# A change to a kernel

A Trainium2 kernel in raw Bass. Each change is traced through the code before it is run; then its result is given, and at the end why.

## The inputs

From the reference program:

~~~python
kernel_name = 'mk_decoder_postln_d2_seqx_r4_a55b09'
~~~

The reference program's inputs, by name, type and shape:

~~~text
x: float32 [4, 1024, 256]
ctx_1024: float32 [4, 77, 256]
L0_attn_rel_pos: float32 [1]
L0_attn_Wq: float32 [256, 256]
L0_attn_Wk: float32 [256, 256]
L0_attn_Wv: float32 [256, 256]
L0_attn_Wo: float32 [256, 256]
L0_xattn_W_out: float32 [256, 256]
L0_xattn_b_out: float32 [256]
L0_ffn_router_w: float32 [256, 64]
L0_ffn_router_b: float32 [64]
L0_ffn_w1: float32 [64, 256, 64]
L0_ffn_b1: float32 [64, 64]
L0_ffn_w2: float32 [64, 64, 256]
L0_ffn_b2: float32 [64, 256]
L0_ffn_sw1: float32 [2, 256, 512]
L0_ffn_sb1: float32 [2, 512]
L0_ffn_sw2: float32 [2, 512, 256]
L0_ffn_sb2: float32 [2, 256]
L1_attn_w_q: float32 [64, 256]
L1_attn_w_k: float32 [64, 256]
L1_attn_w_v: float32 [64, 256]
L1_attn_w_o: float32 [256, 64]
L1_attn_gate: float32 [1]
L1_attn_memory: float32 [64, 64]
L1_attn_memory_norm: float32 [64]
L1_xattn_W_q: float32 [256, 256]
L1_xattn_W_k: float32 [256, 256]
L1_xattn_W_v: float32 [256, 256]
L1_xattn_W_o: float32 [256, 256]
L1_xattn_b_o: float32 [256]
L1_ffn_router_w: float32 [8, 256]
L1_ffn_w_gate: float32 [8, 512, 256]
L1_ffn_w_up: float32 [8, 512, 256]
L1_ffn_w_down: float32 [8, 256, 512]
~~~

## The kernel

This version passes the check below. Parts that the changes do not touch are left out, as marked.

~~~python
from contextlib import ExitStack
import numpy as np
import concourse.bass as bass
from concourse import mybir
F32 = mybir.dt.float32
ALU = mybir.AluOpType
ACT = mybir.ActivationFunctionType
AX = mybir.AxisListType
P = 128
NB, SEQ, DM = 4, 1024, 256
NT = NB * SEQ
KC = DM // P
CTX = 77
XH, XD = 16, 16
# ... lines 15 to 17 left out
MEM = 64
STEPS = SEQ // P
LN_EPS = 1e-5
CLIP = 1e-6
# ... lines 22 to 38 left out
        for job, ring in jobs:
# ... lines 40 to 46 left out
class Shared:
    def __init__(self, nc, sems):
# ... lines 49 to 52 left out
        self.turned, self.ready = take(nc, sems, "turned"), take(nc, sems, "ready")
class Count:
    def __init__(self, sem):
        self.sem, self.n = sem, 0
# ... lines 57 to 131 left out
    for job in order:
# ... lines 133 to 144 left out
    for job in order:
        out.append(job)
        if job in behind:
# ... lines 148 to 161 left out
SEQUENCE1 = [
# ... lines 163 to 165 left out
    ("pv", 3, 3), ("q", 2, 1), ("x0t", 0, 0), ("x0t", 0, 1), ("mx", 2, 0), ("wout", 3, 0), ("mx", 2, 1), ("lqk", 0, 0),
    ("up", 1, 0), ("sig", 0, 0), ("mx", 2, 2), ("lv", 0, 0), ("ct", 1, 0), ("tri", 0, 0), ("tri", 0, 1), ("mx", 2, 3),
    ("wout", 3, 1),
]
def attention_phase(nc, sems, shared, layer, d, src, src_t, dst, dst_t, experts, prefetch, lists, slots, weights, page_ends,
                    spare=None, route=None, block=None,
                    over=(), kept=(), late_on_pool=None, late_on_vector=None, units=None):
    first = layer == 0
    order = with_units(steady(SEQUENCE0)) if first else with_late(steady(SEQUENCE1))
    prep_jobs = [] if first else [(("key", b, 0), "narrow") for b in range(NB)]
    plan = Banks(prep_jobs + bank_jobs(order), {"wide": ["w"], "narrow": [0, 1, 2, 3]}, shared.uses)
    score_scale = 1.0 if first else float(XD) ** -0.5
    E = experts
    R, K = (R0, K0) if first else (R1, K1)
    TS = NB * P
    with ExitStack() as ctx:
        def sb(name, shape, dt=F32):
            return ctx.enter_context(nc.sbuf_tensor(f"{name}_{layer}", shape, dt))
        def sem(name):
            return take(nc, sems, f"{name}_{layer}")
# ... lines 186 to 188 left out
        ident = sb("ident", [P, P])
        head_mask = sb("head_mask", [P, P // XD])
        mask2 = sb("mask2", [P, 2])
        sel_at = sb("sel_at", [P, 4])
        sel = sb("sel", [P, 4, CTX])
        causal = sb("causal", [P, P])
        keys = sb("keys", [P, NB, KC, 2 * CTX])
        vals = sb("vals", [CTX, NB, XH, 2 * XD])
        wout = sb("wout", [P, KC, DM])
        bout = sb("bout", [P, DM])
        router = sb("router", [P, KC, E])
# ... lines 200 to 216 left out
        ctx_t = pt[:, 0, 0:NB * KC * CTX].rearrange("p (b c k) -> p b c k", b=NB, c=KC)
# ... lines 218 to 225 left out
        before = sb("before", [P, P])
        ones_sq = sb("ones_sq", [P, P])
        ones_row = sb("ones_row", [P, E])
        pages_i = sb("pages_i", [P, 2, 2, E], mybir.dt.int32)
        pages = sb("pages", [P, 2, E])
        base = sb("base", [P, E])
# ... lines 232 to 236 left out
        counts = sb("counts", [P, NB + 1, E])
        place = sb("place", [P, NB, E])
        slot = sb("slot", [P, NB, K])
        if first:
            xt = units.sw2[:].rearrange("p (k c n) m -> p k c (n m)", k=2, c=KC)
            wqk = sb("wqk", [P, KC, 2 * DM])
            wv = sb("wv", [P, KC, DM])
            wo = sb("wo", [P, KC, DM])
            scale_qk = sb("scale_qk", [P, 4, P])
            decay_s = sb("decay_s", [P, 2])
            block_mask = sb("block_mask", [P, P])
            state_mask = sb("state_mask", [P, 2, 4, RD])
            router_b = sb("router_b", [P, E])
            b2 = sb("b2", [E, DM])
            sb2 = sb("sb2", [P, 2, DM])
            qk = units.sw1[:].rearrange("p c (a n) -> p (c a) n", a=2)
            v, kr = (units.sx[:, k].rearrange("p c (b n) -> p (c b) n", b=2) for k in range(2))
            prob = spare[:, 0:4096].rearrange("p (h n) -> p h n", h=2)
            z2 = [spare[:, n:n + 1024].rearrange("p (b n) -> p b n", b=NB) for n in (7168, 6144)] + z2
            zero = sb("zero", [P, DM])
            ctx_rows = prob[0:CTX, 0, 0:NB * DM].rearrange("k (b n) -> k b n", b=NB)
            total = sb("total", [P, NB, 2, RD])
            state = sb("state", [P, NB, 2, 4, RD])
            ot = sb("ot", [P, KC, TS])
            x2s = sb("x2s", [P, NB, DM])
            rest = sb("rest", [P, NB, E])
            turned, ratio = sb2[:].rearrange("p a n -> p (a n)"), rest[:].rearrange("p b e -> p (b e)")
            cw = sb("cw", [P, NB, E])
            cwt = sb("cwt", [E, TS])
            qt = x1t
        else:
            xt, qt = (units.sw2[:].rearrange("p (k c n) m -> p k c (n m)", k=2, c=KC)[:, k] for k in range(2))
            wlin = sb("wlin", [P, KC, 3, MEM])
            wo = sb("wo", [P, DM])
            wq = sb("wq", [P, KC, DM])
            wk = sb("wk", [P, KC, DM])
            wv = sb("wv", [P, KC, DM])
            memory = sb("memory", [P, MEM + 1])
            mem_norm = sb("mem_norm", [P, MEM])
            gate = sb("gate", [P, 1])
            mixw = sb("mixw", [P, 2])
            small = sb("small", [P, 4])
            iota = sb("iota", [P, E])
# ... lines 280 to 282 left out
            sigk = sb("sigk", [P, NB, MEM])
            v = sb("v", [P, NB, MEM + 1])
            tri = sb("tri", [P, 2, 2, P])
            state = sb("state", [P, 2, 2 * (MEM + 1)])
            den = sb("den", [P, 2, 3, 4])
            part = sb("part", [P, 2, 2, 2, MEM])
            comb = sb("comb", [P, NB, MEM])
            combt = sb("combt", [P, 2 * P])
            x2 = units.sw1[:].rearrange("p k (b n) -> p k b n", b=NB)
            top_u = sb("top_u", [P, NB, 8], mybir.dt.uint32)
            top_i = sb("top_i", [P, NB * K1])
            hot = sb("hot", [P, NB, K1, E])
# ... lines 295 to 300 stand in the diff
        xt_in = [sem(f"xt_in{k}") for k in range(2)] if first else None
        mv_done = [sem("mv1_done"), sem("mv2_done")]
        rstd = [sem("rstd1"), sem("rstd2")]
        x1_done = sem("x1_done")
        att_done = sem("att_done")
# ... lines 306 to 319 left out
        else:
            gate_exp = sem("gate_exp")
            sig_done = sem("sig_done")
            comb_done = sem("comb_done")
        def filled(eng, job):
            k, use = plan.place[job]
            eng.wait_ge(full[k], use + 1)
            return psum[k]
        def emptied(eng, job):
            k, use = plan.place[job]
            eng.wait_ge(free[k], use + 1)
        def empties(ins, job):
            ins.then_inc(free[plan.place[job][0]], 1)
        def col(t):
            return t.rearrange("(c p) n -> p c n", p=P)
        def blanks(i):
            most = [(NB * P * K0 * (n + 1) // R0 + E - 1) // CLEAR + 1 for n in range(STEPS)]
            return range(most[i - 1] if i else 0, most[i])
        def clearing(n):
# ... lines 339 to 363 stand in the diff
            for of_before, count in over:
                eng.wait_ge(of_before, count)
        @block.sync
        def _(sp):
# ... lines 368 to 373 left out
            def load_t(i):
                span = slice(i * P, (i + 1) * P)
                if first:
                    for b in range(NB):
# ... lines 378 to 385 stand in the diff
            load_t(1)
            prefetch(sp, 0)
            if first:
                sp.wait_ge(pool_ready, 3)
            out_rows = dst.rearrange("(b s) n -> s b n", b=NB)
            for n in range(STEPS + 3 if first else 0):
                for k, at in clearing(n):
                    sp.dma_start(lists[at * CLEAR * R0:(at + 1) * CLEAR * R0, :].rearrange("(p t) n -> p t n", p=P),
                                 zero[:].unsqueeze(1).broadcast_to([P, CLEAR * R0 // P, DM])).then_inc(blank[k], 16)
# ... lines 395 to 400 left out
                if 0 < n and n + 1 < STEPS:
                    filled(sp, ("x1t", n - 1, 0))
                    filled(sp, ("x1t", n - 1, 1))
# ... lines 404 to 412 left out
                if n + 2 < STEPS:
                    filled(sp, ("v", n, 1))
                    filled(sp, ("qk", n, 3))
                    load_t(n + 2)
                if n == STEPS - 1:
                    filled(sp, ("v", n, 1))
                    filled(sp, ("qk", n, 3))
                    sp.dma_start(units.sw2[:], d["sw2"].rearrange("e (c p) n -> p (e c) n", p=P)).then_inc(units.sw2_in, 16)
                    filled(sp, ("up", n, 0))
# ... lines 422 to 432 left out
            for n in range(0 if first else STEPS + 3):
# ... lines 434 to 438 left out
                if 2 <= n < STEPS:
                    filled(sp, ("x1t", n - 2, 0))
                    filled(sp, ("x1t", n - 2, 1))
# ... lines 442 to 453 left out
        def _(pool):
            step = Step(pool, shared.pool_step)
            def norm_scale(which, i):
                var, mean = mv[:, which, :, 1], mv[:, which, :, 0]
                pool.wait_ge(mv_done[which], 2 * (i + 1))
                step(nc.gpsimd.tensor_tensor(rs[:, which, 0], var, eps[:], ALU.add))
                nc.gpsimd.tensor_tensor(rs[:, which, 2], mean, minus[:], ALU.mult)
                step(nc.gpsimd.tensor_tensor(rs[:, which, 1], rs[:, which, 0], half[:], ALU.pow))
                nc.gpsimd.tensor_tensor(rs[:, which, 3], rs[:, which, 2], rs[:, which, 1], ALU.mult)\
# ... lines 463 to 467 left out
            nc.gpsimd.memset(half[:], -0.5)
            nc.gpsimd.memset(minus[:], -1.0)
            nc.gpsimd.memset(eps[:], LN_EPS).then_inc(pool_ready, 1)
            nc.gpsimd.memset(peak[:], 0.0).then_inc(pool_ready, 1)
# ... lines 472 to 478 stand in the diff
                    pool.wait_ge(pool_ready, POOL_READY - 1 + n)
            for stage, i, part_no in order:
                if stage == "late":
                    late_on_pool(pool, i)
                if stage == "ln1":
                    norm_scale(0, i)
                if stage == "ln1" and not first:
                    pool.wait_ge(x1_done, NB * (i + 1))
                    if i >= ahead:
                        emptied(pool, ("wout", i - ahead, 1))
                    nc.gpsimd.tensor_tensor(x1b[:, i % ahead], x[:, i % 2], bout[:].unsqueeze(1).broadcast_to([P, NB, DM]), ALU.add)\
# ... lines 490 to 511 left out
                                in_=x2[:, i % 2, b, :], in_offset=None).then_inc(scattered[i % 2], 16)
            if first:
                pool.wait_ge(blank[STEPS - 1], 16 * len(blanks(STEPS - 1)))
        @block.scalar
        def _(act):
# ... lines 517 to 524 stand in the diff
                pair = slice(2 * p, 2 * p + 2)
                if stage == "unit":
                    units.activate(nc, act, i, wide[:, 0])
                if stage in ("v", "kt"):
                    ps = filled(act, job)
                    move((v if stage == "v" else kr)[:, pair], ps[:].rearrange("p (b n) -> p b n", b=2), job)
                if stage == "mix":
                    ps = filled(act, job)
                    move(ot[:, :, p * 2 * P:(p + 1) * 2 * P], ps[:].rearrange("p (c n) -> p c n", c=KC), job)
                if stage in ("x0t", "x1t", "x2t"):
                    out = {"x0t": xt, "x1t": x1t, "x2t": x2t}[stage]
                    ps = filled(act, job)
# ... lines 537 to 540 left out
                if stage == "lqk":
                    if i:
                        act.wait_ge(sig_done, i)
                    ps = filled(act, job)
                    nc.scalar.activation(grow[:, 0], ps[:], ACT.Exp)
                    empties(nc.scalar.activation(grow[:, 1], ps[:], ACT.Relu), job)
                if stage == "lv":
                    move(vt[:], filled(act, job)[:, 0:2 * P], job)
                if stage == "kvt":
                    ps = filled(act, job)
                    nc.scalar.activation(sigk[:], ps[:, 0:NB * MEM].rearrange("p (b n) -> p b n", b=NB), ACT.Copy)
                    move(v[:, :, 0:MEM], ps[:, NB * MEM:].rearrange("p (b n) -> p b n", b=NB), job)
                if stage == "ct":
                    move(combt[:], filled(act, job)[:, 0:2 * P], job)
                if stage == "q":
                    move(qt[:, p], filled(act, job)[:], job)
                if stage == "mt":
                    move(peak_t[:], filled(act, job)[:], job)
                if stage == "sc":
                    ps = filled(act, job)
                    empties(nc.scalar.activation(pt[0:CTX, p % 2].rearrange("k (j n) -> k j n", j=4), ps[0:CTX],
# ... lines 562 to 565 left out
                if stage == "cwt":
                    ps = filled(act, job)
# ... lines 568 to 583 left out
        def _(dve):
            step = Step(dve, shared.dve_step)
            made = [0]
            def make(ins):
                made[0] += 1
                ins.then_inc(ready, 1)
                dve.wait_ge(ready, made[0])
            def norm_sums(which, job, z, residual):
                stage, i, p = job
                if first or stage == "wout":
# ... lines 594 to 598 left out
                ps = filled(dve, job)
                empties(nc.vector.tensor_tensor(z[:, of], ps[:].rearrange("p (b n) -> p b n", b=2), residual[:, of],
                                                ALU.add), job)
# ... lines 602 to 609 left out
            begin_here(dve)
            if first:
                nc.vector.memset(state[:], 0.0).then_inc(state_done, 1)
                make(nc.vector.memset(total[:], 0.0))
            else:
# ... lines 615 to 662 stand in the diff
                    dve.wait_ge(x1_done, NB * (i + 1))
                    nc.vector.tensor_tensor(x1b[:, i % ahead], x[:, i % 2], bout[:].unsqueeze(1).broadcast_to([P, NB, DM]),
                                            ALU.add).then_inc(x1b_done, 1)
                if stage == "qk":
                    ps = filled(dve, job)
                    empties(nc.vector.tensor_tensor(
                        qk[:, p].rearrange("p (b n) -> p b n", b=NB), ps[:].rearrange("p (b n) -> p b n", b=NB),
                        scale_qk[:, p].unsqueeze(1).broadcast_to([P, NB, P]), ALU.mult), job)
                if stage == "ret":
                    ps = filled(dve, job)
                    empties(nc.vector.tensor_tensor(
                        prob[:, p].rearrange("p (m n) -> p m n", n=P), ps[:].rearrange("p r (m n) -> p (r m) n", n=P),
                        causal[:].unsqueeze(1).broadcast_to([P, 16, P]), ALU.mult), job)
                if stage == "up" and first:
                    ps = filled(dve, job)
                    added = ps[:, 0:NB * 2 * RD].rearrange("p (b g n) -> p b g n", b=NB, g=2)
                    dve.wait_ge(state_done, i + 1)
                    for g in range(2):
                        ins = nc.vector.scalar_tensor_tensor(out=total[:, :, g], in0=total[:, :, g],
                                                             scalar=decay_s[:, g:g + 1], in1=added[:, :, g],
                                                             op0=ALU.mult, op1=ALU.add)
                    empties(ins, job)
                    emptied(dve, job)
                    for g in range(2):
                        ins = nc.vector.tensor_tensor(
                            state[:, :, g], total[:, :, g].unsqueeze(2).broadcast_to([P, NB, 4, RD]),
                            state_mask[:, g].unsqueeze(1).broadcast_to([P, NB, 4, RD]), ALU.mult)
                    ins.then_inc(state_done, 1)
                if stage == "sig":
                    emptied(dve, ("lqk", i, 0))
                    nc.vector.scalar_tensor_tensor(out=sig[:].rearrange("p a b n -> p (a b n)"), in0=grow[:, 0],
                                                   scalar=1.0, in1=grow[:, 1], op0=ALU.min, op1=ALU.add)\
                        .then_inc(sig_done, 1)
                if stage == "tri":
                    ps = filled(dve, job)
                    empties(nc.vector.tensor_tensor(tri[:, p], ps[:, 0:2 * P].rearrange("p (b n) -> p b n", b=2),
                                                    causal[:].unsqueeze(1).broadcast_to([P, 2, P]), ALU.mult), job)
                if stage == "num":
                    ps = filled(dve, job)
                    two = ps[:, 0:4 * (MEM + 1)].rearrange("p (b a n) -> p b a n", b=2, a=2)
                    four = [den[:, p, m].rearrange("p (b a) -> p b a", b=2) for m in range(3)]
                    step(nc.vector.tensor_scalar(four[0], two[:, :, :, MEM], CLIP, None, ALU.max))
                    step(nc.vector.reciprocal(den[:, p, 1], den[:, p, 0]))
                    step(nc.vector.tensor_tensor(four[2], four[1], mixw[:].unsqueeze(1).broadcast_to([P, 2, 2]),
                                                 ALU.mult))
                    for a in range(2):
                        ins = nc.vector.tensor_tensor(part[:, p, a], two[:, :, a, 0:MEM],
                                                      four[2][:, :, a].unsqueeze(2).broadcast_to([P, 2, MEM]), ALU.mult)
                    empties(ins, job)
                    emptied(dve, job)
                    nc.vector.tensor_tensor(comb[:, p:NB:2], part[:, p, 0], part[:, p, 1], ALU.add)\
                        .then_inc(comb_done, 1)
                if stage == "up" and not first:
                    ps = filled(dve, job)
                    if i:
                        emptied(dve, ("up", i - 1, 0))
                    empties(nc.vector.tensor_tensor(state[:, :, 0:MEM + 1], state[:, :, 0:MEM + 1],
                                                    ps[:, 0:2 * (MEM + 1)].rearrange("p (b n) -> p b n", b=2),
                                                    ALU.add), job)
                if stage == "wo":
                    dve.wait_ge(x_in[i % 2], 16 * (i // 2 + 1))
                    norm_sums(0, job, x[:, i % 2], x[:, i % 2])
                if stage == "wout":
                    dve.wait_ge(x1b_done, i + 1)
                    ago = 3 if first else 1
                    if i >= ago:
                        dve.wait_ge(x2_done, NB * (i + 1 - ago))
                        if first:
                            emptied(dve, ("b2", i - ago, 1))
                            filled(dve, ("x2t", i - ago, 1))
                            dve.wait_ge(scattered[i % 3], 16 * NB * K0 * (i // 3))
                    norm_sums(1, job, z2[i % ago], x1b[:, i % ahead])
                if stage == "mx":
                    ps = filled(dve, job)
                    if i == 0:
                        dve.wait_ge(pool_ready, 2)
                    empties(nc.vector.tensor_reduce(
                        peak[:, p].rearrange("p (j n) -> p j n", j=4)[:, :, 0:4],
                        ps[:, :, 0:4 * CTX].rearrange("p j (n k) -> p j n k", n=4), AX.X, ALU.max, negate=True), job)
                if stage == "pv":
                    ps = filled(dve, job)
                    empties(nc.vector.transpose(turned[:], ps[:]), job)
                    emptied(dve, job)
                    step(nc.vector.reciprocal(rden[:], turned[:].rearrange("p (g e) -> p g e", e=2 * XD)[:, :, XD]))
# ... lines 747 to 776 left out
                if stage == "top" and first:
# ... lines 778 to 781 left out
                    step(nc.vector.tensor_tensor(rest[:], chosen[:], ex[:], ALU.mult))
                    if i:
                        dve.wait_ge(sent_cw, 16 * i)
                    nc.vector.tensor_tensor(cw[:], rest[:], tsum[:, 1].unsqueeze(2).broadcast_to([P, NB, E]),
                                            ALU.mult).then_inc(cw_done, 1)
                    for b in range(NB):
                        ins = nc.vector.tensor_tensor(counts[:, b + 1], counts[:, b], chosen[:, b], ALU.add)
# ... lines 789 to 791 left out
                if stage == "top" and not first:
# ... lines 793 to 796 left out
                    step(nc.vector.tensor_tensor(hot[:].rearrange("p b k e -> p (b k) e"),
                                                 iota[:].unsqueeze(1).broadcast_to([P, NB * K1, E]),
                                                 top_i[:].unsqueeze(2).broadcast_to([P, NB * K1, E]), ALU.is_equal))
                    nc.vector.tensor_tensor(weights[:, :, i, :], top8[:, :, 0:K1],
                                            tsum[:, 1].unsqueeze(2).broadcast_to([P, NB, K1]), ALU.mult)
                    step(nc.vector.tensor_tensor(chosen[:], hot[:, :, 0], hot[:, :, 1], ALU.add))
                    for b in range(NB):
                        ins = nc.vector.tensor_tensor(counts[:, b + 1], counts[:, b], chosen[:, b], ALU.add)
# ... lines 805 to 807 left out
                if stage == "rank":
                    ps = filled(dve, job)
                    ranks = ps[:, 0:NB * E].rearrange("p (b e) -> p b e", b=NB)
                    ends = page_ends[:, i]
                    step(nc.vector.tensor_scalar(pages_i[:, 0], ps[:, NB * E:(NB + 2) * E]
                                                 .rearrange("p (a e) -> p a e", a=2), float(R - 1), None, ALU.add))
# ... lines 814 to 816 left out
                    nc.vector.tensor_scalar(book[:, 3], pages[:, 0], float(R), None, ALU.mult)
                    step(nc.vector.tensor_tensor(book[:, 0], pages[:, 1], pages[:, 0], ALU.subtract))
                    step(nc.vector.tensor_tensor_scan(ends, ones_row[:], book[:, 0],
                                                      page_ends[:, i - 1, E - 1:E] if i else 0.0, ALU.mult, ALU.add))
                    step(nc.vector.tensor_tensor(book[:, 1], ends, book[:, 0], ALU.subtract))
                    step(nc.vector.tensor_tensor(book[:, 1], book[:, 1], pages[:, 0], ALU.subtract))
                    step(nc.vector.scalar_tensor_tensor(out=book[:, 2], in0=book[:, 1], scalar=float(R),
                                                        in1=base[:], op0=ALU.mult, op1=ALU.subtract))
                    if first and i:
                        dve.wait_ge(sent_place, 16 * i)
                    nc.vector.tensor_tensor(place[:], ranks, base[:].unsqueeze(1).broadcast_to([P, NB, E]), ALU.add)
                    empties(nc.vector.tensor_tensor(late[:], ranks, book[:, 3].unsqueeze(1)
                                                    .broadcast_to([P, NB, E]), ALU.is_ge), job)
                    emptied(dve, job)
                    step(nc.vector.scalar_tensor_tensor(out=book[:, 1], in0=book[:, 0], scalar=0.0,
                                                        in1=book[:, 2], op0=ALU.is_gt, op1=ALU.mult))
                    step(nc.vector.tensor_tensor(base[:], base[:], book[:, 1], ALU.add))
                    step(nc.vector.tensor_tensor(late[:], late[:], book[:, 2].unsqueeze(1)
                                                 .broadcast_to([P, NB, E]), ALU.mult))
                    step(nc.vector.tensor_tensor(place[:], place[:], late[:], ALU.add))
                    if first:
                        step(nc.vector.tensor_tensor(place[:], place[:], chosen[:], ALU.mult))
# ... lines 839 to 841 left out
                    else:
                        step(nc.vector.tensor_tensor(placed[:], hot[:],
                                                     place[:].unsqueeze(2).broadcast_to([P, NB, K1, E]), ALU.mult))
                        step(nc.vector.tensor_reduce(slot[:], placed[:], AX.X, ALU.add))
                    nc.vector.tensor_copy(slots[:, :, i, :], slot[:]).then_inc(slot_done, 1)
                    if i + 1 < STEPS:
                        dve.wait_ge(mask_done, i + 1)
                        step(nc.vector.tensor_copy(counts[:, 0], counts[:, NB]))
                if stage == "b2":
                    ps = filled(dve, job)
# ... lines 852 to 854 left out
                    empties(nc.vector.tensor_tensor(x2s[:, pair], ps[:].rearrange("p (b n) -> p b n", b=2),
                                                    z2[i % 3][:, pair], ALU.add), job)
        @block.tensor
        def _(pe):
# ... lines 859 to 864 left out
            def fills(ins, job):
                ins.then_inc(full[plan.place[job][0]], 1)
            def quarter(r):
                return slice(32 * r, 32 * (r + 1))
# ... lines 869 to 876 stand in the diff
                        for c in range(KC):
                            mm(out[:, g * CTX:(g + 1) * CTX], wk[:, c, g * P:(g + 1) * P], ctx_t[:, b, c],
                               start=c == 0, stop=c == KC - 1)
# ... lines 880 to 890 stand in the diff
                    units.inward(nc, pe, i, wide[:, 0])
                    if i:
                        units.outward(nc, pe, i - 1, [wide[:, 1], wide[:, 2]])
                if stage in MARKS:
                    continue
                if stage in ("tri", "num") or (stage == "wo" and not first):
# ... lines 897 to 901 left out
                if stage == "qk":
                    pe.wait_ge(xt_in[i % 2], 64 * (i // 2 + 1))
                    for c in range(KC):
                        ins = mm(out[:], wqk[:, c, p * P:(p + 1) * P], xt[:, i % 2, c], start=c == 0, stop=c == KC - 1)
                    fills(ins, job)
                if stage == "v":
                    pe.wait_ge(xt_in[i % 2], 64 * (i // 2 + 1))
                    for bb in range(2):
                        for c in range(KC):
                            ins = mm(out[:, bb * DM:(bb + 1) * DM], xt[:, i % 2, c, toks(2 * p + bb)], wv[:, c],
                                     start=c == 0, stop=c == KC - 1)
                    fills(ins, job)
                if stage == "kt":
                    for a in range(2, 4):
                        emptied(pe, ("qk", i, a))
                    for bb in range(2):
                        for c in range(KC):
                            ins = tr(out[:, (bb * KC + c) * P:(bb * KC + c + 1) * P], qk[:, 2 + c, toks(2 * p + bb)],
                                     ident[:])
# ... lines 921 to 931 left out
                if stage == "mix":
# ... lines 933 to 935 left out
                    for bb in range(2):
                        b = 2 * p + bb
                        for g in range(2):
                            at = g * 2 * P + bb * P
                            for r in range(4):
                                mm(out[quarter(r), at:at + P], state[:, b, g, r], qk[:, g, toks(b)], start=True,
                                   stop=False, skip_group_check=True)
                            for r in range(4):
                                h = 4 * g + r
                                of = (r * 4 + bb * 2 + g) * P
                                ins = mm(out[quarter(r), at:at + P], v[:, b, h * RD:(h + 1) * RD],
                                         prob[:, p, of:of + P], start=False, stop=True, skip_group_check=True)
# ... lines 948 to 960 left out
                if stage == "wo" and first:
                    emptied(pe, ("mix", i, p))
                    for bb in range(2):
                        for c in range(KC):
                            ins = mm(out[:, bb * DM:(bb + 1) * DM], ot[:, c, toks(2 * p + bb)], wo[:, c],
                                     start=c == 0, stop=c == KC - 1)
                    fills(ins, job)
                if stage in ("x0t", "x1t", "x2t"):
# ... lines 969 to 972 left out
                    for bb in range(2):
                        b = 2 * p + bb
                        of = x[:, i % 2, b] if stage != "x2t" else z2[i % 3][:, b] if first else x2[:, i % 2, b]
                        for c in range(KC):
                            ins = tr(out[:, (bb * KC + c) * P:(bb * KC + c + 1) * P], of[:, c * P:(c + 1) * P], ident[:])
# ... lines 978 to 1178 left out
def feed_phase(nc, sems, shared_sems, d, w1, w_in, lists, page_ends, results, slots, weights, last_x2, last_slots, src, src_t, dst,
# ... lines 1180 to 1184 left out
    with ExitStack() as ctx:
        def sb(name, shape, dt=F32):
            return ctx.enter_context(nc.sbuf_tensor(f"e_{name}", shape, dt))
        def sem(name):
            return take(nc, sems, f"e_{name}")
# ... lines 1190 to 1196 left out
        base = spare[:, 4096:5120].rearrange("p (b n) -> p b n", b=NB)
        same = last_x2.rearrange("p b n -> p (b n)").rearrange("p (b k e) -> p b k e", b=2, k=K0)
        ident = sb("ident", [P, P])
# ... lines 1200 to 1238 left out
        ready = shared_sems.ready
        loads2 = [(ident[:], d["ident"]), (tile_no[:], d["tile_no"].rearrange("p b k -> p (b k)"))]
# ... lines 1241 to 1251 left out
        def scale(pool, s):
            pool.wait_ge(mv_done, s + 1)
            nc.gpsimd.tensor_tensor(mv[:, s % 2, :, 2], mv[:, s % 2, :, 1], eps[:], ALU.add).then_inc(ve_done, 1)
# ... lines 1255 to 1332 left out
        def _(sp):
# ... lines 1334 to 1340 left out
            def load_rows(s):
                if s:
                    sp.wait_ge(base_sent, 16 * s)
                sp.dma_start(base, by_step[s * P:(s + 1) * P]).then_inc(base_in, 16)
            def send_base(s):
                sp.wait_ge(sy_used, s + 1)
                sp.dma_start(out_by_step[s * P:(s + 1) * P], base).then_inc(base_sent, 16)
# ... lines 1348 to 1389 left out
        def _(pool):
# ... lines 1391 to 1401 left out
            nc.gpsimd.memset(eps[:], LN_EPS).then_inc(ready, 1)
            pool.wait_ge(ready, 1)
# ... lines 1404 to 1604 left out
def gated_phase(nc, sems, shared, d, wg, wu, w_in, lists, page_ends, results, slots, weights, src, dst, block, over,
# ... lines 1606 to 1611 left out
    with ExitStack() as ctx:
        def sb(name, shape, dt=F32):
            return ctx.enter_context(nc.sbuf_tensor(f"d_{name}", shape, dt))
        def sem(name):
            return take(nc, sems, f"d_{name}")
# ... lines 1617 to 1620 left out
        ident = sb("ident", [P, P])
# ... lines 1622 to 1629 left out
        gate = sb("gate", [P, 2, H1])
# ... lines 1631 to 1640 left out
        consts, wd_in = sem("consts"), sem("wd_in")
# ... lines 1642 to 1653 left out
        loads = [(ident[:], d["ident"]), (tile_no[:], d["tile_no"].rearrange("p b k -> p (b k)"))]
# ... lines 1655 to 1662 left out
        def _(sp):
# ... lines 1664 to 1675 left out
            for dst_ap, src_ap in loads:
                sp.dma_start(dst_ap, src_ap).then_inc(consts, 16)
# ... lines 1678 to 1704 left out
        def _(pool):
            begin_here(pool)
            nc.gpsimd.memset(half[:], -0.5)
            nc.gpsimd.memset(eps[:], LN_EPS).then_inc(shared.ready, 1)
            pool.wait_ge(shared.ready, 2)
# ... lines 1710 to 1720 left out
            def scale(u):
                pool.wait_ge(mv_done, u + 1)
                nc.gpsimd.tensor_tensor(mv[:, u % 4, 2:3], mv[:, u % 4, 1:2], eps[:], ALU.add).then_inc(ve_done, 1)
# ... lines 1724 to 1733 left out
        def _(act):
# ... lines 1735 to 1740 left out
            for T in range(PAGES1):
# ... lines 1742 to 1744 left out
                nc.scalar.activation(gate[:, T % 2], gp[T % 2][:], ACT.Silu).then_inc(g_done, 1)
# ... lines 1746 to 1748 left out
        def _(dve):
# ... lines 1750 to 1756 left out
            dve.wait_ge(consts, 16 * len(loads))
# ... lines 1758 to 1779 left out
            for kind, n in order:
                if kind == "tile":
# ... lines 1782 to 1787 left out
                    nc.vector.tensor_tensor(h[:, n % 2], gate[:, n % 2], up[n % 2][:], ALU.mult).then_inc(h_done, 1)
# ... lines 1789 to 1792 left out
                if kind == "sum":
# ... lines 1794 to 1801 left out
                    nc.vector.scalar_tensor_tensor(out=sum_of, in0=picked[:, n % NG, 1], scalar=weights[:, b, s, 1:2],
                                                   in1=sum_of, op0=ALU.mult, op1=ALU.add).then_inc(summed, 1)
# ... lines 1804 to 1808 left out
                if kind == "norm":
                    s, b = n // NB, n % NB
                    dve.wait_ge(rstd, n + 1)
                    nc.vector.tensor_scalar(acc[:, s % NA, b], acc[:, s % NA, b], mv[:, n % 4, 0:1], mv[:, n % 4, 3:4],
                                            ALU.subtract, ALU.mult).then_inc(out_done, 1)
        @block.tensor
        def _(pe):
# ... lines 1816 to 1849 left out
            pe.wait_ge(consts, 16 * len(loads))
            pe.wait_ge(plan, PLANNED - 1)
            tr(hp[0:1, 0:P], of_page[:], ident[:]).then_inc(shared.turned, 1)
# ... lines 1853 to 1861 left out
def decoder(nc, a, out):
# ... lines 1863 to 1871 left out
    layer0.update(wq=a["L0_wq"], wk=a["L0_wk"], wv=a["L0_wv"], wo=a["L0_wo"], wout=a["L0_wout"], bout=a["L0_bout"],
                  router=a["L0_router"], router_b=a["L0_router_b"], b2=a["L0_b2"], sb2=a["L0_sb2"],
                  sw1=a["L0_sw1"], sw2=a["L0_sw2"], sb1=a["L0_sb1"])
    layer1 = {k: a[k] for k in ("ident", "head_mask", "ctx_t", "causal", "iota", "before", "ones_sq")}
    layer1.update(wq1=a["L1_mq"], wk1=a["L1_mk"], wv1=a["L1_mv"], wo1=a["L1_mo"], gate=a["L1_gate"],
                  memory=a["L1_memory"], mem_norm=a["L1_norm"], mem_norm_rows=a["L1_norm_rows"],
                  wq=a["L1_wq"], wk=a["L1_wk"], wv=a["L1_wv"], wout=a["L1_wout"], bout=a["L1_bout"],
                  router=a["L1_router"])
    with ExitStack() as ctx:
        big = ctx.enter_context(nc.sbuf_tensor("big", [P, 4 * 4096], F32))
# ... lines 1882 to 1900 left out
        with nc.Block() as block:
# ... lines 1902 to 1905 left out
            over, kept, late_on_pool, late_on_vector = feed_phase(
                nc, sems, shared, dict(w2=a["L0_w2"], b1=a["L0_b1"], ident=a["ident"], tile_no=a["dest"]), as_cols[0], w_in, lists0, page_ends0, results0,
# ... lines 1908 to 1913 left out
            gated_phase(nc, sems, shared, dict(wd=a["L1_wd"], ident=a["ident"], tile_no=a["dest"]), as_cols[0], as_cols[1], w_in,
# ... lines 1915 to 1975 left out
~~~

## The check

Each version is built for the chip and then run in the instruction-level simulator with its race detector on. The run must end, and the outputs must be finite and agree with the reference within bounds. A version can fail by a data race, a semaphore race, a deadlock, NaN or inf, wrong values, a read of memory that it has not written, or a refusal by the build. The simulator fills memory that was never written with NaN and refuses most reads of bytes that still belong to an earlier tile. The race detector takes semaphore waits and drains, with what follows from them, as order. Queue order serves between TensorE's matmuls and transposes, except in the row-tile case below; on another engine it does not order a compute instruction's write after an earlier compute instruction's read, whatever the distance. It also counts as data races, when nothing orders them, two engines on one PSUM bank and 32-partition quadrant, reads included; two matmuls from different row tiles of one tiling mode into one bank and quadrant; and two Pool instructions in which different Q7 cores both read or both write the same 16 partitions, the cores being counted from each operand's start partition. A wait on an engine's compute instruction covers its earlier compute instructions. Most reads of SBUF or PSUM bytes last written under another tensor's name are refused, padding included.

## Change 1, to the kernel above

~~~diff
--- before.py
+++ after.py
@@ -295,6 +295,7 @@
             placed = sb("placed", [P, NB, K1, E])
         full, free = shared.full, shared.free
         consts = sem("consts")
+        consts_soon = sem("consts_soon") if first else None
         ready = sem("ready")
         pool_ready = sem("pool_ready")
         x_in = [sem(f"x_in{k}") for k in range(2)]
@@ -339,25 +340,31 @@
             if n < 3:
                 return [(0, at) for at in blanks(0)[n * 2:(n + 1) * 2]]
             return [(n - 2, at) for at in blanks(n - 2)] if n - 2 < STEPS else []
-        loads = [(ident[:], d["ident"]), (head_mask[:], d["head_mask"]), (causal[:], d["causal"]),
-                 (wout[:], col(d["wout"])), (bout[:], d["bout"]), (router[:], col(d["router"])),
-                 (before[:], d["before"]), (ones_sq[:], d["ones_sq"]),
-                 (ctx_t, d["ctx_t"].rearrange("b (c p) n -> p b c n", p=P))]
+        loads = [(ident[:], d["ident"]), (head_mask[:], d["head_mask"])]
+        others = [(causal[:], d["causal"]), (wout[:], col(d["wout"])), (bout[:], d["bout"]), (router[:], col(d["router"])),
+                  (before[:], d["before"]), (ones_sq[:], d["ones_sq"])]
+        context = (ctx_t, d["ctx_t"].rearrange("b (c p) n -> p b c n", p=P))
         if first:
-            loads += [(wqk[:, :, 0:DM], col(d["wq"])), (wqk[:, :, DM:], col(d["wk"])), (wv[:], col(d["wv"])),
-                      (wo[:], col(d["wo"])), (scale_qk[:, 0:2], d["decay_q"]), (decay_s[:], d["decay_s"]),
-                      (block_mask[:], d["block_mask"]),
+            loads = [loads[1]] + others[1:] + [context]
+            others = []
+            soon = [(wv[:], col(d["wv"])), (wqk[:, :, 0:DM], col(d["wq"])), (wqk[:, :, DM:], col(d["wk"])),
+                    (scale_qk[:, 0:2], d["decay_q"]), (decay_s[:], d["decay_s"]), (block_mask[:], d["block_mask"]),
+                    (causal[:], d["causal"]), (ident[:], d["ident"])]
+            loads += [(wo[:], col(d["wo"])),
                       (router_b[:], d["router_b"].broadcast_to([P, E])), (b2[:], d["b2"]),
                       (sb2[:], d["sb2"]),
                       (ctx_rows, d["ctx"].rearrange("b k n -> k b n"))]
         else:
+            soon = []
+            loads = [context, (wk[:], col(d["wk"])), (wv[:], col(d["wv"]))] + loads
             loads += [(wlin[:, :, 0], col(d["wq1"])), (wlin[:, :, 1], col(d["wk1"])), (wlin[:, :, 2], col(d["wv1"])),
-                      (wq[:], col(d["wq"])), (wk[:], col(d["wk"])), (wv[:], col(d["wv"])),
-                      (mem_norm[:], d["mem_norm_rows"]), (gate[:], d["gate"]), (iota[:], d["iota"])]
+                      (mem_norm[:], d["mem_norm_rows"])]
+            others = [(gate[:], d["gate"])] + others + [(wq[:], col(d["wq"])), (iota[:], d["iota"])]
             for h in range(2):
                 rows_h = slice(h * MEM, (h + 1) * MEM)
-                loads += [(wo[rows_h], d["wo1"]), (memory[rows_h, 0:MEM], d["memory"]),
-                          (memory[rows_h, MEM:], d["mem_norm"])]
+                others += [(wo[rows_h], d["wo1"])]
+                loads += [(memory[rows_h, 0:MEM], d["memory"]), (memory[rows_h, MEM:], d["mem_norm"])]
+        CONSTS = 16 * (len(loads) + len(others))
         READY = 24 if first else 24
         POOL_READY = 5 if first else 2
         def begin_here(eng):
@@ -378,8 +385,10 @@
                         sp.dma_start(xt[:, i % 2, :, b * P:(b + 1) * P],
                                      src_t[b, :, span].rearrange("(c p) n -> p c n", p=P)).then_inc(xt_in[i % 2], 16)
             begin_here(sp)
+            load_t(0)
+            for dst_ap, src_ap in soon:
+                sp.dma_start(dst_ap, src_ap).then_inc(consts_soon, 16)
             load(0)
-            load_t(0)
             for dst_ap, src_ap in loads:
                 sp.dma_start(dst_ap, src_ap).then_inc(consts, 16)
             load(1)
@@ -472,7 +481,7 @@
             if first:
                 nc.gpsimd.memset(zero[:], 0.0).then_inc(pool_ready, 1)
             pool.wait_ge(pool_ready, POOL_READY - (2 if first else 0))
-            pool.wait_ge(consts, 16 * len(loads))
+            pool.wait_ge(consts, CONSTS)
             if first:
                 for n in range(ES):
                     nc.gpsimd.tensor_tensor(b2[:], b2[:], sb2[0:E, n], ALU.add).then_inc(pool_ready, 1)
@@ -517,8 +526,10 @@
             def move(out, in_, job):
                 empties(nc.scalar.activation(out, in_, ACT.Copy), job)
             begin_here(act)
+            for dst_ap, src_ap in others:
+                act.dma_start(dst_ap, src_ap).then_inc(consts, 16)
             if not first:
-                act.wait_ge(consts, 16 * len(loads))
+                act.wait_ge(consts, CONSTS)
                 nc.scalar.activation(small[:, 0:1], gate[:], ACT.Exp, scale=-1.0).then_inc(gate_exp, 1)
             for job in order:
                 stage, i, p = job
@@ -615,48 +626,54 @@
                 make(nc.vector.memset(state[:], 0.0))
                 make(nc.vector.memset(v[:], 1.0))
             make(nc.vector.memset(vals[:], 1.0))
-            dve.wait_ge(consts, 16 * len(loads))
-            make(nc.vector.tensor_reduce(mask2[:], head_mask[:].rearrange("p (m h) -> p h m", h=2), AX.X, ALU.add))
-            make(nc.vector.tensor_reduce(sel_at[:], ident[:].rearrange("p (r n) -> p n r", r=4)[:, 0:4], AX.X, ALU.add))
-            make(nc.vector.tensor_copy(sel[:], sel_at[:].unsqueeze(2).broadcast_to([P, 4, CTX])))
-            make(nc.vector.memset(ones_row[:], 1.0))
-            make(nc.vector.memset(base[:], 0.0))
-            make(nc.vector.memset(counts[:], 0.0))
             if first:
+                dve.wait_ge(consts_soon, 16 * len(soon))
                 make(nc.vector.reciprocal(scale_qk[:, 2:4], scale_qk[:, 0:2]))
                 make(nc.vector.tensor_scalar(scale_qk[:, 2:4], scale_qk[:, 2:4], float(RD) ** -0.5, None, ALU.mult))
                 for g in range(2):
                     make(nc.vector.tensor_scalar(state_mask[:, g].rearrange("p r n -> p (r n)"), block_mask[:],
                                                  decay_s[:, g:g + 1], None, ALU.mult))
-            else:
-                dve.wait_ge(gate_exp, 1)
-                make(nc.vector.tensor_scalar(small[:, 1:2], small[:, 0:1], 1.0, None, ALU.add))
-                make(nc.vector.reciprocal(small[:, 2:3], small[:, 1:2]))
-                make(nc.vector.tensor_scalar(mixw[:, 0:1], small[:, 2:3], -1.0, 1.0, ALU.mult, ALU.add))
-                make(nc.vector.tensor_reduce(small[:, 3:4], mem_norm[:], AX.X, ALU.add))
-                make(nc.vector.tensor_scalar(small[:, 3:4], small[:, 3:4], CLIP, None, ALU.is_ge))
-                make(nc.vector.tensor_tensor(mixw[:, 1:2], small[:, 3:4], small[:, 2:3], ALU.mult))
-                make(nc.vector.tensor_copy(state[:, :, MEM + 1:], memory[:].unsqueeze(1)
-                                           .broadcast_to([P, 2, MEM + 1])))
-            for b in range(NB):
-                if first:
-                    kin, vin = ctx_t[:, b], ctx_rows[:, b]
-                else:
-                    ps = filled(dve, ("key", b, 0))
-                    kin = ps[:, 0:KC * CTX].rearrange("p (c k) -> p c k", c=KC)
-                    vin = ps[0:CTX, DM:2 * DM]
-                for h in range(2):
-                    make(nc.vector.tensor_scalar(keys[:, b, :, h * CTX:(h + 1) * CTX], kin, mask2[:, h:h + 1], None,
-                                                 ALU.mult))
-                ins = nc.vector.tensor_copy(vals[:, b, :, 0:XD], vin.rearrange("k (g e) -> k g e", e=XD))
-                if first:
-                    make(ins)
-                else:
-                    empties(ins, ("key", b, 0))
-                    emptied(dve, ("key", b, 0))
-            assert made[0] == READY, made
+            def lay_out():
+                dve.wait_ge(consts, CONSTS)
+                make(nc.vector.tensor_reduce(mask2[:], head_mask[:].rearrange("p (m h) -> p h m", h=2), AX.X, ALU.add))
+                make(nc.vector.tensor_reduce(sel_at[:], ident[:].rearrange("p (r n) -> p n r", r=4)[:, 0:4], AX.X, ALU.add))
+                make(nc.vector.tensor_copy(sel[:], sel_at[:].unsqueeze(2).broadcast_to([P, 4, CTX])))
+                make(nc.vector.memset(ones_row[:], 1.0))
+                make(nc.vector.memset(base[:], 0.0))
+                make(nc.vector.memset(counts[:], 0.0))
+                if not first:
+                    dve.wait_ge(gate_exp, 1)
+                    make(nc.vector.tensor_scalar(small[:, 1:2], small[:, 0:1], 1.0, None, ALU.add))
+                    make(nc.vector.reciprocal(small[:, 2:3], small[:, 1:2]))
+                    make(nc.vector.tensor_scalar(mixw[:, 0:1], small[:, 2:3], -1.0, 1.0, ALU.mult, ALU.add))
+                    make(nc.vector.tensor_reduce(small[:, 3:4], mem_norm[:], AX.X, ALU.add))
+                    make(nc.vector.tensor_scalar(small[:, 3:4], small[:, 3:4], CLIP, None, ALU.is_ge))
+                    make(nc.vector.tensor_tensor(mixw[:, 1:2], small[:, 3:4], small[:, 2:3], ALU.mult))
+                    make(nc.vector.tensor_copy(state[:, :, MEM + 1:], memory[:].unsqueeze(1)
+                                               .broadcast_to([P, 2, MEM + 1])))
+                for b in range(NB):
+                    if first:
+                        kin, vin = ctx_t[:, b], ctx_rows[:, b]
+                    else:
+                        ps = filled(dve, ("key", b, 0))
+                        kin = ps[:, 0:KC * CTX].rearrange("p (c k) -> p c k", c=KC)
+                        vin = ps[0:CTX, DM:2 * DM]
+                    for h in range(2):
+                        make(nc.vector.tensor_scalar(keys[:, b, :, h * CTX:(h + 1) * CTX], kin, mask2[:, h:h + 1], None,
+                                                     ALU.mult))
+                    ins = nc.vector.tensor_copy(vals[:, b, :, 0:XD], vin.rearrange("k (g e) -> k g e", e=XD))
+                    if first:
+                        make(ins)
+                    else:
+                        empties(ins, ("key", b, 0))
+                        emptied(dve, ("key", b, 0))
+                assert made[0] == READY, made
+            if not first:
+                lay_out()
             for job in order:
                 stage, i, p = job
+                if first and job == ("mx", 0, 0):
+                    lay_out()
                 if stage == "late":
                     late_on_vector(dve, i)
                 if stage == "res":
@@ -869,8 +886,10 @@
             def toks(b):
                 return slice(b * P, (b + 1) * P)
             begin_here(pe)
-            pe.wait_ge(consts, 16 * len(loads))
-            if not first:
+            if first:
+                pe.wait_ge(consts_soon, 16 * len(soon))
+            else:
+                pe.wait_ge(consts, CONSTS)
                 for b in range(NB):
                     out = take_bank(("key", b, 0))
                     for g in range(KC):
@@ -880,11 +899,16 @@
                     for c in range(KC):
                         ins = mm(out[0:CTX, DM:2 * DM], ctx_t[:, b, c], wv[:, c], start=c == 0, stop=c == KC - 1)
                     fills(ins, ("key", b, 0))
-            pe.wait_ge(ready, READY)
             if first:
                 pe.wait_ge(state_done, 1)
+            else:
+                pe.wait_ge(ready, READY)
             for job in order:
                 stage, i, p = job
+                if first and job == ("wo", 0, 0):
+                    pe.wait_ge(consts, CONSTS)
+                if first and job == ("mx", 0, 0):
+                    pe.wait_ge(ready, READY)
                 if stage == "unit":
                     if i == 0:
                         emptied(pe, ("sc", STEPS - 1, NB - 1))
~~~

### Trace

**Step 1. Hunks in order.**
- H1: `consts_soon`, a new semaphore in layer 0 only.
- H2: `loads` is split into `loads` (SP, `consts`), `others` (ACT, `consts`) and `soon` (SP, `consts_soon`). `CONSTS = 16 * (len(loads) + len(others))` replaces the old total.
- H3: SP issues `load_t(0)`, then `soon`, then `load(0)`, then `loads`.
- H4: Pool waits `CONSTS`.
- H5: ACT issues `others` after `begin_here(act)` and waits `CONSTS` in layer 1.
- H6: DVE in layer 0 waits only `consts_soon`, builds `scale_qk` and `state_mask`, and enters the job loop. The rest moves into `lay_out()`, called at `("mx", 0, 0)` in layer 0 and before the loop in layer 1. It touches `mask2`, `sel`, `keys`, `vals`, `base`, `counts`, `ctx_t` and `ctx_rows`.
- H7: PE in layer 0 waits `consts_soon` at the start. Its `CONSTS` wait moves to `("wo", 0, 0)` and its `READY` wait to `("mx", 0, 0)`.

**Step 2. Is every constant still loaded, and is the count right?**
In layer 0, `loads = [loads[1]] + others[1:] + [context]` gives head_mask, wout, bout, router, before, ones_sq and ctx_t, which is 7. Then wo, router_b, b2, sb2 and ctx_rows make 12. `others` is empty, so CONSTS is 192. `soon` holds wv, both wqk halves, decay_q, decay_s, block_mask, causal and ident: 8 transfers, 128. The old list had 9 + 11 = 20, and 12 + 8 = 20, so nothing is lost.

In layer 1, `loads` is ctx_t, wk, wv, ident, head_mask, three wlin, mem_norm, and two transfers per h: 13. `others` is gate, six shared constants, wq, iota and two wo: 11. CONSTS is 384. The old list was 9 + 9 + 6 = 24. Both engines increment the one semaphore, but every printed waiter waits for the full 384, which needs each of the 24 increments of 16.

**Step 3. READY in layer 0.**
`make` calls: `total` 1, `vals` 1, `scale_qk` 2, `state_mask` 2, so 6 before the loop. `lay_out` adds mask2, sel_at, sel, ones_row, base and counts for 12, then three per b over four b for 24. That equals `READY = 24`. The `assert` is inside `lay_out`, after the last `make`. In layer 1: state, v and vals are 3, the common six make 9, the gate group of seven makes 16, and two per b make 24. The total agrees.

**Step 4. Do early layer-0 jobs have their constants?**
PE `qk` reads `wqk` and `xt`, `v` reads `wv`, and `kt` reads `ident`. These come from `soon` or carry their own `xt_in` wait. DVE `qk` reads `scale_qk`; both its parts exist after the `soon` wait and the `make` steps. DVE `ret` reads `causal`, which is in `soon`. PE `mix` reads `state`, whose first value is covered by `state_done >= 1`. No early consumer shown reads a constant from the late list, and `wo` is read by PE only after `pe.wait_ge(consts, CONSTS)`.

DVE's `up` uses `decay_s` and `state_mask`, which are made before the loop. These inputs are satisfied.

**Step 5. Where do the late constants land?**
The late list writes `ctx_t` and `ctx_rows`, which are views, not buffers of their own:
- `ctx_t = pt[:, 0, 0:NB * KC * CTX]`
- `prob = spare[:, 0:4096].rearrange("p (h n) -> p h n", h=2)`
- `ctx_rows = prob[0:CTX, 0, 0:NB * DM]`

So `ctx_rows` is spare columns 0 to 1023 on partitions 0 to 76, the front half of `prob[:, 0]`, which is columns 0 to 2047. Question: who writes `prob[:, 0]`, and is that after the last read of `ctx_rows`?

The writer is DVE's `ret` with p = 0: `nc.vector.tensor_tensor(prob[:, p]...)`, all 2048 columns on 128 partitions. The reader is `lay_out`: `vin = ctx_rows[:, b]`, copied to `vals[:, b, :, 0:XD]`.

**Step 6. Order of `ret` and `lay_out` in step 0.**
`mix` for i = 0 has PE read `prob[:, p, of:of + P]`. `wo` waits `emptied(pe, ("mix", i, p))` and reads `ot`. The result of `wo` forms x1, whose transpose feeds the cross-attention scores that `mx` reduces. The full layer-0 sequence is left out, but this dataflow puts `("ret", 0, 0)` before `("mx", 0, 0)` in any order that computes the layer.

Before the change, DVE waited all of `consts` and copied every `ctx_rows[:, b]` to `vals` before its first job, so the overlay was dead when `ret` came. Now DVE reaches `ret` having waited only `consts_soon >= 128`.

**Step 7. Is the `ctx_rows` DMA ordered with the `ret` write by another path?**
The chain to `ret` is: SP `xt_in` and `consts_soon`, PE's `qk` and score matmuls, `filled(dve, job)`, then the write. PE waits `consts` only at `("wo", 0, 0)`, after `mix`, which consumes the `prob` that `ret` produced. Pool's and ACT's work cannot gate the score matmuls with `consts`: ACT in layer 0 has no `consts` wait shown, and Pool's is for b2.

SP issues the `ctx_rows` DMA last of the 12 in `loads`, after `soon` and `load(0)`. The Trainium skill says DMAs on one queue are not completed in order and that the full semaphore increment is the only sign of landing. Even queue order would not help, since `consts_soon` covers transfers issued before this one.

So a DMA write to spare columns 0 to 1023, partitions 0 to 76, and a DVE write to the same bytes have nothing ordering them. This is a write against write race. PE's `mix` reads of `prob` race with the same DMA.

**Step 8. What follows if timing happens to separate them?**
If the DMA lands first, `ret` overwrites the context rows, and later `lay_out` copies causal-masked scores into `vals`: finite but wrong. If it lands later, `mix` uses corrupted scores. Neither order gives a right result, but the detector flags the missing order first.

**Step 9. Remaining places.**
`ctx_t` in `pt`: the shown writer is ACT's `sc` job, which needs PE scores made with `keys` and `sel`, after `mx`; PE waits READY at `("mx", 0, 0)`, so the overlay is read before that. Other views of `pt` lie in left-out lines. Layer 1 keeps `lay_out` before the loop, so no such overlay problem arises there.

Deadlock: DVE enters `lay_out` before processing `mx(0,0)`, waiting inside it only on DMAs and its own `make` steps, and PE waits `ready` there; the increments depend on PE only through jobs that PE issues before that wait in the same `order`, so no cycle forms in the printed lines. `act.dma_start` is a legal HWDGE issue.

**Step 10. Weighing.**
The counts, the constant split and the waits are coherent, but moving `lay_out` past `ret` breaks the lifetime of `ctx_rows` inside `prob`. The unordered pair (DMA into `ctx_rows`, DVE write of `prob[:, 0]`) exists on every schedule in step 0 and comes before any output is compared. The wrong values of step 8 rank second. The forecast is a data race.

Verdict before the run: it fails with a data race (chance of passing: 4 in 100).

### Result

The version failed with a data race.

~~~text
RaceCondition: Single-core race (core 0)
WRITE(big) without proper synchronization with prior op WRITE(big) that updates consts_0 to 192, but this WRITE only waited on consts_0 >= 0. The prior op is SDMA packets on HWDGE queue of SP (qSPDynamicHW) engines 0,1,2,3,4,5,6,7,8,9,10 (#24 on engine 0).
Prior Instruction I-76 :  SP DMACopy out=[dt.float32@big_set+8192:[[16384, 77], [256, 4], [1, 256]]] in=[dt.float32@in_ctx_set:[[256, 77], [19712, 4], [1, 256]]] queue=qSPDynamicHW mode=Copy oob_is_err=True cce_op=AluOpType.bypass single_packet=False ant_dge_precooked=True  update:S[consts_0]+=16
Current Instruction I-1586 : DVE TensorTensor wait:S[fullw]>=1 out=[dt.float32@big_set+8192:[[16384, 128], [1, 2048]]] in=[dt.float32@wide_set:[[2048, 128], [1, 2048]], dt.float32@causal_0_set:[[128, 128], [0, 16], [1, 128]]] op=AluOpType.mult  update:S[freew]++1
~~~

## Trying a fix

Step 7 found it: I-76 is the `ctx_rows` DMA at big+8192, `consts_0` reaches 192, and I-1586 is `ret` on `prob[:, 0]`. The rows need bytes idle until `lay_out`; `z2[1]`, unused until step 1's `wout`, keeps the late wait.

~~~diff
--- before.py
+++ after.py
@@ -255,5 +255,5 @@
             z2 = [spare[:, n:n + 1024].rearrange("p (b n) -> p b n", b=NB) for n in (7168, 6144)] + z2
             zero = sb("zero", [P, DM])
-            ctx_rows = prob[0:CTX, 0, 0:NB * DM].rearrange("k (b n) -> k b n", b=NB)
+            ctx_rows = z2[1][0:CTX]
             total = sb("total", [P, NB, 2, RD])
             state = sb("state", [P, NB, 2, 4, RD])
~~~

`z2[1]` is spare columns 6144 to 7167, outside `prob`, with the same four by 256 shape. DVE reads the rows in `lay_out` after waiting for 192, and writes `z2[1]` only at step 1's `wout`, later in its own stream. No space or count changes. The risk is a left-out view over those columns, or a hidden early use of `pt`, where `ctx_t` lies; a pass is more likely than not. Chance of passing: 80 in 100.

The patched version passed the check.

The run confirms that `z2[1]` can hold the context rows until `lay_out`; the left-out lines, in which the forecast saw its risk, brought no failure. It was not run on a chip. The patch cures the fault, adds no wait and gives up no part of the change. The forecast's "only at step 1's `wout`" is false: `z2[i % ago]` with `ago` 3 is written there at steps 4 and 7 too, after `lay_out`.

## Why change 1 failed

A buffer lent to a load may be written again only after the load's full completion increment and the last read of what it brought. The first half is the message's rule, and the Trainium skill's page on DMA agrees that only the full increment shows that the data has landed. The second follows from `lay_out` copying the rows. Before the change, DVE's full `consts` wait and its copy into `vals`, both ahead of the job loop, protected these lines.

A chip could be harmed (not run): a DMA that lands early is overwritten before `lay_out` copies it, and one that lands between `ret` and `mix` corrupts `prob`.

The trace in hindsight. The forecast was right. Steps 5 to 7 decided it.

Step 8 is false in "Neither order gives a right result": a DMA landing after PE's `mix` has read `prob[:, 0]` and before `lay_out` spoils nothing, unless a later `ret` comes first, and that order is not printed. For the same reason "If it lands later, `mix` uses corrupted scores" holds only for a landing before that read.

The counts hold on recounting: 12 and 8 transfers in layer 0, 13 and 11 in layer 1, READY 24 in both.

Step 6 inferred `ret` before `mx` from dataflow, since the layer-0 sequence is left out; the message shows `ret` without the `consts` wait. Step 9's doubts on `pt` and deadlock also touch left-out lines; the patched version leaves `ctx_t` in `pt` and the waits as they were, and it passed.

To carry over. When a wait on constant loads and the work that consumes them move later, check every load destination that is a view of a shared buffer. The first job that writes the same bytes must still come after both the load's full increment and the last read of the loaded data.
